# A change to a kernel

A Trainium2 kernel in Tile for eight cores. Each change is traced through the code before it is run; then its result is given, and at the end why.

## The reference

~~~python
import numpy as np
import jax
import jax.numpy as jnp
def _softmax(x, axis=-1):
    return jax.nn.softmax(x, axis=axis)
def _gelu(x):
    return jax.nn.gelu(x, approximate=True)
def _silu(x):
    return jax.nn.silu(x)
def _sigmoid(x):
    return jax.nn.sigmoid(x)
def _layernorm(x, axis=-1, eps=1e-05):
    m = jnp.mean(x, axis=axis, keepdims=True)
    v = jnp.var(x, axis=axis, keepdims=True)
    return (x - m) / jnp.sqrt(v + eps)
def _scatter_add(tgt, idx, src, axis=0):
    return tgt.at[idx].add(src)
def _segment_sum(src, seg, n):
    return jax.ops.segment_sum(src, seg, n)
kernel_name = 'mk_conv_preact_d2_conv_nhwc384_r4_81de7d'
def setup_float32(seed: int=0):
    np.random.seed(seed)
    _w = jnp.asarray
    def _rec_inputs():
        import jax
        import jax.numpy as jnp
        _gk = jax.random.key(0)
        x = -0.0001476 + 0.9999 * jax.random.normal(jax.random.fold_in(_gk, 1), (32, 56, 56, 96), jnp.float32)
        return x
    x = _rec_inputs()
    def _L0_conv_setup():
        import jax, jax.numpy as jnp
        import numpy as np
        B, H, W, C = (32, 56, 56, 96)
        HEADS, K, PAD, STRIDE = (12, 3, 1, 2)
        KK = K * K
        key = jax.random.key(0)
        ks = jax.random.split(key, 5)
        x = jax.random.normal(ks[0], (B, H, W, C), jnp.float32)
        W_v = jax.random.normal(ks[1], (C, C), jnp.float32) / np.float32(np.sqrt(C))
        W_a = jax.random.normal(ks[2], (C, KK * KK * HEADS), jnp.float32) / np.float32(np.sqrt(C))
        b_a = jnp.zeros((KK * KK * HEADS,), jnp.float32)
        W_o = jax.random.normal(ks[3], (C, C), jnp.float32) / np.float32(np.sqrt(C))
        b_o = jnp.zeros((C,), jnp.float32)
        return {'x': x, 'W_v': W_v, 'W_a': W_a, 'b_a': b_a, 'W_o': W_o, 'b_o': b_o}
    _L0_conv_all = _L0_conv_setup()
    _L0_conv_in = {k: v for k, v in _L0_conv_all.items() if k in ('W_v', 'W_a', 'b_a', 'W_o', 'b_o')}
    del _L0_conv_all
    def _L1_conv_setup():
        import jax, jax.numpy as jnp
        import numpy as np
        from jax import lax
        key = jax.random.key(0)
        k1, k2 = jax.random.split(key)
        x = jax.random.normal(k1, (16, 28, 28, 96), dtype=jnp.float32)
        w = jax.random.normal(k2, (3, 3, 96, 1), dtype=jnp.float32)
        return {'x': x, 'w': w}
    _L1_conv_all = _L1_conv_setup()
    _L1_conv_in = {k: v for k, v in _L1_conv_all.items() if k in ('w',)}
    del _L1_conv_all
    return {'x': x, 'L0_conv_W_v': _L0_conv_in['W_v'], 'L0_conv_W_a': _L0_conv_in['W_a'], 'L0_conv_b_a': _L0_conv_in['b_a'], 'L0_conv_W_o': _L0_conv_in['W_o'], 'L0_conv_b_o': _L0_conv_in['b_o'], 'L1_conv_w': _L1_conv_in['w']}
def reference_float32(x, L0_conv_W_v, L0_conv_W_a, L0_conv_b_a, L0_conv_W_o, L0_conv_b_o, L1_conv_w):
    import jax
    import jax.numpy as jnp
    def _L0_conv_ref(x, W_v, W_a, b_a, W_o, b_o):
        import jax, jax.numpy as jnp
        import numpy as np
        B, H, W, C = (32, 56, 56, 96)
        HEADS, K, PAD, STRIDE = (12, 3, 1, 2)
        KK = K * K
        b, hh, ww, c = x.shape
        hd = c // HEADS
        h, w = (-(-hh // STRIDE), -(-ww // STRIDE))
        scale = hd ** (-0.5)
        ii = (jnp.arange(h) * STRIDE)[:, None] + jnp.arange(K)
        jj = (jnp.arange(w) * STRIDE)[:, None] + jnp.arange(K)
        v = x @ W_v
        v_pad = jnp.pad(v, ((0, 0), (PAD, PAD), (PAD, PAD), (0, 0)))
        v_patch = v_pad[:, ii[:, :, None, None], jj[None, None, :, :], :]
        v_un = v_patch.transpose(0, 1, 3, 2, 4, 5).reshape(b, h * w, KK, HEADS, hd).transpose(0, 3, 1, 2, 4)
        x_pool = x.reshape(b, h, STRIDE, w, STRIDE, c).mean(axis=(2, 4))
        a = x_pool @ W_a + b_a
        a = a.reshape(b, h * w, HEADS, KK, KK).transpose(0, 2, 1, 3, 4)
        a = jax.nn.softmax(a * scale, axis=-1)
        out = jnp.einsum('bnpqk,bnpkd->bnpqd', a, v_un)
        out = out.transpose(0, 2, 3, 1, 4).reshape(b, h, w, K, K, c).transpose(0, 1, 3, 2, 4, 5)
        folded = jnp.zeros((b, hh + 2 * PAD, ww + 2 * PAD, c), x.dtype)
        folded = folded.at[:, ii[:, :, None, None], jj[None, None, :, :], :].add(out)
        y = folded[:, PAD:PAD + hh, PAD:PAD + ww, :]
        return y @ W_o + b_o
    def _L1_conv_ref(x, w):
        import jax, jax.numpy as jnp
        import numpy as np
        from jax import lax
        kh, kw, C, mult = w.shape
        w_clip = jnp.clip(w, -1.0, 1.0)
        binary_kernel = w_clip + lax.stop_gradient(jnp.sign(w_clip) - w_clip)
        k = binary_kernel.reshape(kh, kw, 1, C * mult)
        out = lax.conv_general_dilated(x, k, window_strides=(1, 1), padding='SAME', rhs_dilation=(1, 1), dimension_numbers=('NHWC', 'HWIO', 'NHWC'), feature_group_count=C)
        return out
    def _gn(v, G=32, eps=1e-05):
        B_, H_, W_, C_ = v.shape
        g = v.reshape(B_, H_, W_, G, C_ // G)
        m = jnp.mean(g, axis=(1, 2, 4), keepdims=True)
        s = jnp.var(g, axis=(1, 2, 4), keepdims=True)
        return ((g - m) / jnp.sqrt(s + eps)).reshape(v.shape)
    def _ln_c(v, eps=1e-06):
        m = jnp.mean(v, axis=-1, keepdims=True)
        s = jnp.var(v, axis=-1, keepdims=True)
        return (v - m) / jnp.sqrt(s + eps)
    def _ln_t(v, eps=1e-05):
        m = jnp.mean(v, axis=-1, keepdims=True)
        s = jnp.var(v, axis=-1, keepdims=True)
        return (v - m) / jnp.sqrt(s + eps)
    def _to_tokens(v):
        B_, H_, W_, C_ = v.shape
        return v.reshape(B_, H_ * W_, C_)
    def _from_tokens(t, like):
        return t.reshape(like.shape)
    x = x + _L0_conv_ref(_gn(x), L0_conv_W_v, L0_conv_W_a, L0_conv_b_a, L0_conv_W_o, L0_conv_b_o)
    x = x + _L1_conv_ref(_gn(x), L1_conv_w)
    return x
_drawn_inputs = setup_float32
def setup_float32(seed=0):
    import zlib
    import numpy as np
    out = dict(_drawn_inputs(seed))
    spreads = {'L0_conv_b_a': (0.0, 0.58), 'L0_conv_b_o': (0.0, 0.1)}
    factors = {}
    for name, (base, spread) in spreads.items():
        noise = np.random.default_rng([zlib.crc32(name.encode()), seed]).standard_normal(out[name].shape)
        drawn = base * np.exp(spread * noise) if base else spread * noise
        out[name] = jnp.asarray(drawn.astype(out[name].dtype))
    for name, factor in factors.items():
        out[name] = (out[name] * factor).astype(out[name].dtype)
    return out
def setup_inputs():
    return {k: jnp.asarray(v).astype(jnp.bfloat16) for k, v in setup_float32(0).items()}
def reference(**inputs):
    out = reference_float32(**{k: v.astype(jnp.float32) for k, v in inputs.items()})
    return jax.tree.map(lambda v: v.astype(jnp.bfloat16), out)
~~~

## The kernel

This version passes the check below.

~~~python
import numpy as np
from concourse import bass, mybir
from concourse.libnrt import (
    PhysicalAddress,
    get_dma_mask_from_physical,
    logical_to_physical_core_id,
)
BF = mybir.dt.bfloat16
F32 = mybir.dt.float32
AF = mybir.ActivationFunctionType
ALU = mybir.AluOpType
NIMG = 4
TLW = 9 * 512 + 16
NE = 492
def input_shard_spec():
    return {"x": (("core_a", "core_b", "hbm"), None, None, None)}
def V(ap, off, dims, p0=None, p1=None):
    a = ap[:] if p0 is None else ap[p0:p1]
    return bass.AP(a.tensor, a.offset + off, [a.ap[0]] + [list(d) for d in dims])
def _bf(a):
    import ml_dtypes
    return np.asarray(a, dtype=ml_dtypes.bfloat16)
NPR = 3
def kernel(tc, ins, outs):
    nc = tc.nc
    x, out = ins["x"], outs[0]
    w_v, w_a, b_a = ins["L0_conv_W_v"], ins["L0_conv_W_a"], ins["L0_conv_b_a"]
    w_o, b_o, w_c = ins["L0_conv_W_o"], ins["L0_conv_b_o"], ins["L1_conv_w"]
    rbuf = [
        nc.dram_tensor(f"rbuf{n}", [7, 56, 56, 96], BF) for n in range(NIMG)
    ]
    with (
        tc.sbuf_pool(name="const", bufs=1) as cp,
        tc.sbuf_pool(name="work", bufs=1) as wp,
        tc.psum_pool(name="ps", bufs=1) as pp,
        tc.collective(
            replica_groups=[list(range(8))],
            shared_outs=[rb[:] for rb in rbuf],
            sems=9,
        ) as tcc,
    ):
        nc.scalar.preload_act_table_set("natural_log_exp_and_others")
        ones = cp.tile([128, 192], BF, name="ones")
        nc.gpsimd.memset(ones[:], 1.0)
        mhalf = cp.tile([96, 1], F32, name="mhalf")
        nc.gpsimd.memset(mhalf[:], -0.5)
        X = [cp.tile([128, 14 * 192 + 32], BF, name=f"X{n}") for n in range(NIMG)]
        nc.vector.memset(X[0][:, 0:1360], 0.0)
        nc.gpsimd.memset(X[0][:, 1360:], 0.0)
        nc.vector.memset(X[1][:], 0.0)
        nc.vector.memset(X[2][:], 0.0)
        nc.gpsimd.memset(X[3][:], 0.0)
        def load(n, ib, q):
            q.dma_start(
                out=V(X[n], 0, [[192, 14], [1, 192]], 32 * ib, 32 * ib + 28),
                in_=x[n, 14 * ib : 14 * ib + 14, :, :].rearrange(
                    "r (j two) c -> j r (two c)", two=2
                ),
            )
        load(0, 0, nc.sync)
        load(0, 1, nc.scalar)
        load(0, 2, nc.sync)
        load(0, 3, nc.scalar)
        eye = np.eye(128, dtype=np.float32)
        mj = (np.arange(128) % 32 < 27).astype(np.float32)
        mi = (np.arange(128) < 96).astype(np.float32)
        big = 1.0e18
        pm = np.zeros((128, 96), np.float32)
        for h in range(12):
            for d in range(8):
                pm[h * 8 + d, d * 12 + h] = 1.0
        cpk = np.concatenate(
            [eye, np.concatenate([eye[:64, :64]] * 2, 0),
             np.diag(big * (1.0 - mj)), np.diag(big * (1.0 - mi)), pm], 1)
        CW = cpk.shape[1]
        cpk_d = nc.inline_tensor(_bf(cpk), name="cpk_d")
        cpkt = cp.tile([128, CW], BF, name="cpkt")
        nc.sync.dma_start(out=cpkt[:], in_=cpk_d[:, :])
        ident = cpkt[:, 0:128]
        i2 = cpkt[:, 128:192]
        bigj = cpkt[:, 192:320]
        bigi = cpkt[:, 320:448]
        pmt = cpkt[0:96, 448:544]
        grp = np.kron(np.eye(32), np.ones((3, 3))).astype(np.float32) / (56 * 56 * 3.0)
        fpk_d = nc.inline_tensor(
            np.concatenate([eye[:96, :96], grp], 1).astype(np.float32), name="fpk_d"
        )
        fpk = cp.tile([96, 192], F32, name="fpk")
        nc.scalar.dma_start(out=fpk[:], in_=fpk_d[:, :])
        identf = fpk[:, 0:96]
        grpm = fpk[:, 96:192]
        wa_st = cp.tile([97, 972], BF, name="wa_st")
        nc.sync.dma_start(out=wa_st[0:96, :], in_=w_a[:, :])
        nc.scalar.dma_start(out=wa_st[96:97, :], in_=b_a[:].unsqueeze(0))
        wv_st = cp.tile([96, 96], BF, name="wv_st")
        nc.scalar.dma_start(out=wv_st[:], in_=w_v[:, :])
        wo_st = cp.tile([96, 96], BF, name="wo_st")
        nc.sync.dma_start(out=wo_st[:], in_=w_o[:, :])
        bo_st = cp.tile([96, 1], BF, name="bo_st")
        nc.scalar.dma_start(out=bo_st[:], in_=b_o[:].unsqueeze(1))
        wc_st = cp.tile([96, 9], BF, name="wc_st")
        nc.scalar.dma_start(
            out=wc_st[:], in_=w_c.rearrange("kh kw c o -> c (kh kw o)")
        )
        for n in range(1, NIMG):
            for ib in range(4):
                load(n, ib, nc.sync)
        wa = cp.tile([97, 2 * NE], BF, name="wa")
        def wcp(dst, cnt, src):
            dims = [c for c in cnt]
            so, ss = src
            sz = 1
            ds = []
            for c in reversed(dims):
                ds.insert(0, [sz, c])
                sz *= c
            nc.scalar.activation(
                V(wa, dst, ds), V(wa_st, so, [[s, c] for s, c in zip(ss, dims)]),
                AF.Identity,
            )
        for qi, q in enumerate((4, 5, 7, 8)):
            wcp(qi * 108, (3, 3, 12), (q * 9, (1, 3, 81)))
        wcp(432, (2, 2, 12), (4, (1, 3, 81)))
        wcp(480, (12,), (8, (81,)))
        B0 = NE
        for qi, q in enumerate((3, 6)):
            wcp(B0 + qi * 72, (2, 3, 12), (q * 9 + 1, (1, 3, 81)))
        wcp(B0 + 144, (2, 3, 12), (27, (27, 3, 81)))
        wcp(B0 + 216, (2, 3, 12), (9, (9, 1, 81)))
        for qi, q in enumerate((1, 2)):
            wcp(B0 + 288 + qi * 72, (3, 2, 12), (q * 9 + 3, (1, 3, 81)))
        wcp(B0 + 432, (3, 12), (0, (1, 81)))
        wcp(B0 + 468, (2, 12), (3, (3, 81)))
        wv = cp.tile([96, 96], BF, name="wv")
        nc.scalar.activation(
            V(wv, 0, [[12, 8], [1, 12]]), V(wv_st, 0, [[1, 8], [8, 12]]), AF.Identity
        )
        def pair(name, shape, dt=BF, n=2, p=96):
            return [cp.tile([p] + shape, dt, name=f"{name}{k}") for k in range(n)]
        S = 17 * 96
        xn = pair("xn", [TLW])
        x1 = pair("x1", [TLW], p=128)
        xn2 = pair("xn2", [TLW], p=128, n=1)
        xp = pair("xp", [8 * 128 + 16], p=97)
        VT = pair("VT", [5 * S], p=128)
        PRs = pair("PR", [64 * 96], p=128, n=NPR)
        yb = pair("yb", [2 * 384 + 32], p=128)
        zer_d = nc.inline_tensor(_bf(np.zeros((1, 2 * S))), name="zer_d")
        def edges(t, eng):
            eng.memset(V(t, 0, [[1, 512]], 0, t.shape[0]), 0.0)
            eng.memset(V(t, 8 * 512, [[1, 528]], 0, t.shape[0]), 0.0)
            eng.memset(V(t, 512, [[32, 112], [30, 2], [1, 2]], 0, t.shape[0]), 0.0)
        bo = cp.tile([96, 1], F32, name="bo")
        wo = cp.tile([96, 96], BF, name="wo")
        wcs = cp.tile([96, 9], F32, name="wcs")
        wcn = cp.tile([96, 9], F32, name="wcn")
        diag = cp.tile([128, 10, 64], BF, name="diag")
        dfull = cp.tile([96, 10, 96], BF, name="dfull")
        def early_setup():
            edges(xn[0], nc.vector)
            for k in range(2):
                nc.gpsimd.memset(xp[k][96:97, :], 4.0)
                nc.gpsimd.memset(xp[k][0:96, 1024:], 0.0)
                nc.gpsimd.dma_start(
                    out=V(VT[k], 0, [[1, S]], 0, 1), in_=zer_d[:, 0:S]
                )
                nc.gpsimd.dma_start(
                    out=V(VT[k], 3 * S, [[1, 2 * S]], 127, 128), in_=zer_d[:, :]
                )
            edges(xn[1], nc.vector)
        def late_setup():
            for t in yb:
                nc.gpsimd.memset(t[:, 768:], 0.0)
            nc.gpsimd.tensor_scalar(wcs[:], wc_st[:], 0.0, None, op0=ALU.is_gt)
            nc.gpsimd.tensor_scalar(wcn[:], wc_st[:], 0.0, None, op0=ALU.is_lt)
            nc.gpsimd.tensor_tensor(wcs[:], wcs[:], wcn[:], op=ALU.subtract)
            nc.gpsimd.memset(diag[96:128, :, :], 0.0)
            for t in range(9):
                nc.gpsimd.tensor_scalar(
                    dfull[:, t, :], ident[0:96, 0:96], wcs[:, t : t + 1], None,
                    op0=ALU.mult,
                )
            nc.gpsimd.tensor_copy(out=dfull[:, 9, :], in_=ident[0:96, 0:96])
            nc.gpsimd.tensor_copy(out=diag[0:64, :, :], in_=dfull[0:64, :, 0:64])
            nc.gpsimd.memset(diag[64:96, :, 32:64], 0.0)
            nc.gpsimd.tensor_copy(out=diag[64:96, :, 0:32], in_=dfull[64:96, :, 64:96])
            for t in x1 + xn2:
                nc.gpsimd.memset(t[96:128, :], 0.0)
                edges(t, nc.gpsimd)
        def wsetup():
            nc.scalar.activation(bo[:], bo_st[:], AF.Identity)
            ps = pp.tile([96, 96], F32, name="wo_ps", tag="one", bufs=6)
            nc.tensor.matmul(ps[:], pmt, wo_st[:], start=True, stop=True)
            nc.scalar.activation(wo[:], ps[:], AF.Identity)
        gst = {}
        def gs1(key, st):
            ps = pp.tile([96, 2], F32, name="gs_ps", tag="one", bufs=6)
            nc.tensor.matmul(ps[:], grpm, st[:], start=True, stop=True)
            gst[key] = ps
        def gs2(key):
            ps = gst[key]
            m = wp.tile([96, 2], F32, name="gs_m", tag="gs_m", bufs=2)
            nc.vector.tensor_copy(out=m[:], in_=ps[:])
            v = wp.tile([96, 1], F32, name="gs_v", tag="gs_v", bufs=2)
            nc.vector.scalar_tensor_tensor(
                out=v[:], in0=m[:, 0:1], scalar=m[:, 0:1], in1=m[:, 1:2],
                op0=ALU.mult, op1=ALU.subtract,
            )
            nc.vector.tensor_scalar(v[:], v[:], -1.0, 1e-5, op0=ALU.mult, op1=ALU.add)
            s = cp.tile([96, 1], F32, name=f"gs_s{key}")
            nc.gpsimd.tensor_tensor(s[:], v[:], mhalf[:], op=ALU.pow)
            t = cp.tile([96, 1], F32, name=f"gs_t{key}")
            nc.vector.scalar_tensor_tensor(
                out=t[:], in0=m[:, 0:1], scalar=-1.0, in1=s[:],
                op0=ALU.mult, op1=ALU.mult,
            )
            gst[key] = (s, t)
        def interior(t, i0=0, ni=7):
            return V(t, (i0 + 1) * 512 + 2, [[32, 16 * ni], [1, 28]], 0, 96)
        def halos(t, lo=True, hi=True):
            if hi:
                nc.vector.tensor_copy(
                    out=V(t, 8 * 512, [[128, 4], [1, 96]], 0, 96),
                    in_=V(t, 512 + 32, [[128, 4], [1, 96]], 0, 96),
                )
            if lo:
                nc.vector.tensor_copy(
                    out=V(t, 256 + 32, [[128, 2], [1, 96]], 0, 96),
                    in_=V(t, 7 * 512 + 256, [[128, 2], [1, 96]], 0, 96),
                )
        grams = {}
        def gram(n):
            Xn = X[n]
            gr = pp.tile([128, 98], F32, name="gram", tag="one", bufs=6)
            for k in range(28):
                blk = Xn[:, k * 96 : k * 96 + 128]
                nc.tensor.matmul(
                    gr[:, 0:96], blk, Xn[:, k * 96 : k * 96 + 96],
                    start=(k == 0), stop=(k == 27), skip_group_check=True,
                )
                nc.tensor.matmul(
                    gr[:, 96:98], blk, ones[:, 0:2],
                    start=False, stop=(k == 27), skip_group_check=True,
                )
            grams[n] = gr
        def gstat(n):
            gr = grams[n]
            st = wp.tile([96, 2], F32, name="st", tag="st", bufs=4)
            junk = wp.tile([96, 96], F32, name="junk", tag="junkg", bufs=2)
            nc.vector.tensor_copy(out=st[:, 0:1], in_=gr[0:96, 96:97])
            nc.vector.scalar_tensor_tensor(
                out=junk[:], in0=gr[0:96, 0:96], scalar=1.0, in1=identf,
                op0=ALU.mult, op1=ALU.mult, accum_out=st[:, 1:2],
            )
            grams[n] = st
        def tposes(n, h):
            ni = 2 if h < 3 else 1
            ps = pp.tile([96, 1024], BF, name="xT_ps", tag="one", bufs=6)
            for u in range(4 * ni):
                k = 8 * h + u
                nc.tensor.transpose(
                    ps[:, u * 128 : u * 128 + 128], X[n][:, k * 96 : k * 96 + 96], ident
                )
            return ps
        def xevac(n, h, ps, dve=False):
            ni = 2 if h < 3 else 1
            s, t = gst[f"a{n}"]
            if dve:
                nc.vector.tensor_scalar(
                    interior(xn[n % 2], 2 * h, ni),
                    V(ps, 0, [[32, 16 * ni], [1, 28]], 0, 96),
                    s[:], t[:], op0=ALU.mult, op1=ALU.add,
                )
                return
            nc.scalar.activation(
                interior(xn[n % 2], 2 * h, ni),
                V(ps, 0, [[32, 16 * ni], [1, 28]]),
                AF.Identity, bias=t[:], scale=s[:],
            )
        def pooled(n, i0=0, i1=8):
            b = n % 2
            m = i1 - i0
            tmp = wp.tile([96, 8, 256], BF, name="ptmp", tag="ptmp", bufs=1)
            o = 512 * (1 + i0)
            nc.vector.tensor_tensor(
                tmp[:, i0:i1, :],
                V(xn[b], o, [[512, m], [1, 256]]),
                V(xn[b], o + 256, [[512, m], [1, 256]]),
                op=ALU.add,
            )
            nc.vector.tensor_tensor(
                V(xp[b], 128 * i0, [[128, m], [1, 128]], 0, 96),
                tmp[:, i0:i1, 0:128],
                tmp[:, i0:i1, 128:256],
                op=ALU.add,
            )
        def values(n, c):
            b = n % 2
            R0 = 5 * c
            nr = min(5, 17 - R0)
            for co in range(2):
                ps = pp.tile([128, 512], F32, name="v_ps", tag="one", bufs=6)
                for r in range(nr):
                    rr = R0 + r - 1
                    off = (rr // 2 + 1) * 512 + (2 * (rr % 2) + co) * 128 + 2
                    nc.tensor.matmul(
                        ps[:, r * 96 : r * 96 + 96],
                        xn[b][:, off : off + 128],
                        wv[:],
                        start=True, stop=True,
                    )
                nc.scalar.activation(
                    V(VT[b], (1 + co) * S + R0 * 96, [[1, nr * 96]]),
                    ps[:, 0 : nr * 96],
                    AF.Identity,
                )
        def shifts(n, R0=0, R1=17):
            b = n % 2
            w = (R1 - R0) * 96
            o = R0 * 96
            for p0, p1 in ((0, 112), (112, 127)):
                nc.sync.dma_start(
                    out=V(VT[b], 3 * S + o, [[S, 2], [1, w]], p0, p1),
                    in_=V(VT[b], S + o, [[S, 2], [1, w]], p0 + 1, p1 + 1),
                )
                nc.sync.dma_start(
                    out=V(VT[b], o, [[1, w]], p0 + 1, p1 + 1),
                    in_=V(VT[b], 2 * S + o, [[1, w]], p0, p1),
                )
        BT = ((0, 4), (4, 3))
        Es = {}
        TS = 2 * NE
        def logits(n, ii):
            b = n % 2
            bt = 0 if ii < 4 else 1
            i0, T = BT[bt]
            if ii == i0:
                Es[n, bt] = wp.tile([128, T, TS], BF, name=f"E{bt}", tag=f"E{bt}", bufs=2)
            e = Es[n, bt]
            def S_(di, dj):
                o = (ii + di) * 128 + 2 + dj
                return xp[b][:, o : o + 128]
            banks = (
                ((0, 432, S_(0, 0)), (432, 60, S_(1, 1))),
                ((432, 60, S_(1, 1)), (0, 216, S_(0, 1)), (216, 216, S_(1, 0))),
            )
            for bk, segs in enumerate(banks):
                ps = pp.tile([128, 512], F32, name="l_ps", tag="one", bufs=6)
                for o, w, lhs in segs:
                    nc.tensor.matmul(
                        ps[:, o : o + w], lhs, wa[:, bk * NE + o : bk * NE + o + w],
                        start=True, stop=True, skip_group_check=True,
                    )
                nc.scalar.activation(
                    e[:, ii - i0, bk * NE : bk * NE + NE], ps[:, 0:NE], AF.Exp,
                    scale=float(0.25 * 8.0 ** -0.5),
                )
        rs = {}
        def denoms(n, bt, t0=0, T=None):
            e = Es[n, bt]
            T = BT[bt][1] if T is None else T
            eo = t0 * TS
            dn = pp.tile([128, 512], F32, name="den", tag="one", bufs=6)
            o1, o3, o2, o0 = 0, 48 * T, 72 * T, 96 * T
            regs = (
                (o1, 4, 108, [k * 12 for k in range(9)], None),
                (o3, 2, 72, [NE + 288 + k * 12 for k in range(6)],
                 (36, [NE + 216 + k * 12 for k in range(3)])),
                (o2, 2, 72, [NE + k * 12 for k in range(6)],
                 (36, [NE + 144 + k * 12 for k in range(3)])),
                (o0, 1, 0, [432 + k * 12 for k in range(4)]
                 + [NE + 432 + k * 12 for k in range(5)], None),
            )
            for ro_, nq, qs, offs, extra in regs:
                lst = [(o, qs) for o in offs]
                if extra:
                    lst += [(o, extra[0]) for o in extra[1]]
                for k, (o, q_) in enumerate(lst):
                    nc.tensor.matmul(
                        dn[:, ro_ : ro_ + T * nq * 12].rearrange(
                            "p (t q h) -> p t q h", t=T, q=nq
                        ),
                        ident,
                        V(e, eo + o, [[TS, T], [q_, nq], [1, 12]]),
                        start=(k == 0 and ro_ == 0), stop=(k == len(lst) - 1),
                        skip_group_check=True,
                    )
            W = 108 * T
            masks = [(o2, 36 * T, bigj)]
            if bt == 1:
                masks += [(o3 + 24 * (T - 1), 24, bigi), (o0 + 12 * (T - 1), 12, bigi)]
            for mo, mw, mt in masks:
                nc.tensor.matmul(
                    dn[:, mo : mo + mw], mt, ones[:, 0:mw],
                    start=False, stop=True, skip_group_check=True,
                )
            lf = wp.tile([128, 432], F32, name="lf", tag="lf", bufs=2)
            r = wp.tile([128, 432], BF, name="r", tag="r", bufs=2)
            nc.scalar.activation(lf[:, 0:W], dn[:, 0:W], AF.Ln)
            nc.scalar.activation(r[:, 0:W], lf[:, 0:W], AF.Exp, scale=-1.0)
            rs[n, bt, t0] = r
        def normalise(n, bt, t0=0, T=None):
            e, r = Es[n, bt], rs[n, bt, t0]
            T = BT[bt][1] if T is None else T
            eo = t0 * TS
            o1, o3, o2, o0 = 0, 48 * T, 72 * T, 96 * T
            def norm(o, nq, nk, ro_):
                ap = V(e, eo + o, [[TS, T], [1, nq * nk * 12]])
                nc.vector.tensor_tensor(
                    ap, ap, V(r, ro_, [[12, T * nq], [0, nk], [1, 12]]), op=ALU.mult
                )
            norm(0, 4, 9, o1)
            norm(432, 1, 4, o0)
            norm(NE, 2, 6, o2)
            norm(NE + 144, 2, 3, o2)
            norm(NE + 216, 2, 3, o3)
            norm(NE + 288, 2, 6, o3)
            norm(NE + 432, 1, 5, o0)
            def addto(od, dd, os_, ds):
                a = V(e, eo + od, dd)
                nc.vector.tensor_tensor(a, a, V(e, eo + os_, ds), op=ALU.add)
            addto(108 + 72, [[TS, T], [216, 2], [1, 36]],
                  NE + 144, [[TS, T], [36, 2], [1, 36]])
            addto(216 + 24, [[TS, T], [36, 6], [1, 12]],
                  NE + 216, [[TS, T], [12, 6], [1, 12]])
            addto(324 + 96, [[TS, T], [1, 12]], NE + 432, [[TS, T], [1, 12]])
            addto(NE + 72 + 24, [[TS, T], [36, 2], [1, 12]],
                  NE + 444, [[TS, T], [12, 2], [1, 12]])
            addto(NE + 288 + 72 + 48, [[TS, T], [1, 24]],
                  NE + 468, [[TS, T], [1, 24]])
        sms, yTs = {}, {}
        def products(n, ii):
            VTb = VT[n % 2]
            bt = 0 if ii < 4 else 1
            e, eo = Es[n, bt], (ii - BT[bt][0]) * TS
            PR = PRs[(7 * n + ii) % NPR]
            r0 = 2 * ii * 96
            def prod(po, nq, ncc, nr, cs0, rofs, eofs):
                w = nq * ncc * nr
                nc.vector.tensor_tensor(
                    V(PR, po, [[1, w * 96]]),
                    V(VTb, cs0 * S + r0 + rofs * 96,
                      ([[0, nq]] if nq > 1 else []) + [[S, ncc], [1, nr * 96]]),
                    V(e, eo + eofs, [[12, w], [0, 8], [1, 12]]),
                    op=ALU.mult,
                )
            prod(0, 4, 3, 3, 0, 0, 0)
            prod(3456, 2, 2, 3, 3, 0, NE)
            prod(3456 + 1152, 2, 3, 2, 0, 3, NE + 288)
            prod(3456 + 2304, 1, 2, 2, 3, 3, 432)
        P1 = [(k * 96, 864, 4, 0, 1) for k in range(9)]
        P2 = [(3456 + k * 96, 576, 2, 1, 2) for k in range(6)]
        P3 = [(4608 + k * 96, 576, 2, 2, 1) for k in range(6)]
        P4 = [(5760 + k * 96, 96, 1, 3, 1) for k in range(4)]
        HALF = (P1[:5] + P2[:3] + P3[:2] + P4[:2], P1[5:] + P2[3:] + P3[2:] + P4[2:])
        def ysum(n, ii):
            PR = PRs[(7 * n + ii) % NPR]
            ps = pp.tile([128, 2, 512], F32, name="y_ps", tag="y", bufs=1)
            for k in range(max(len(h) for h in HALF)):
                for c in range(2):
                    if k >= len(HALF[c]):
                        continue
                    o, qs, nq, c0, cs = HALF[c][k]
                    for r in range(2):
                        nc.tensor.matmul(
                            V(ps, r * 512 + c0 * 96, [[cs * 96, nq], [1, 96]],
                              64 * c, 64 * c + 64),
                            i2[64 * r : 64 * r + 64, :],
                            V(PR, o, [[qs, nq], [1, 96]], 64 * r, 64 * r + 64),
                            start=(k == 0), stop=(k == len(HALF[c]) - 1),
                            tile_position=(64 * r, 64 * c),
                            skip_group_check=True,
                        )
            nc.scalar.activation(
                yb[ii % 2][:, 0:768].rearrange("p (r f) -> p r f", r=2),
                ps[:, :, 0:384],
                AF.Identity,
            )
        def yflip(n, ii):
            y = yb[ii % 2]
            ps = pp.tile([128, 512], F32, name="yf_ps", tag="one", bufs=6)
            for cls in range(4):
                for r in range(2):
                    o = r * 384 + cls * 96
                    nc.tensor.matmul(
                        ps[:, cls * 128 + 64 * r : cls * 128 + 64 * r + 64],
                        y[:, o : o + 128],
                        i2,
                        start=True, stop=True, skip_group_check=True,
                    )
            yT = wp.tile([96, 512], BF, name="yT", tag="yT", bufs=2)
            nc.scalar.activation(yT[:], ps[0:96, :], AF.Identity)
            yTs[n, ii] = yT
        def project(n, ii):
            b = n % 2
            if ii == 0:
                sms[n] = wp.tile([96, 2, 7], F32, name="x1s", tag="x1s", bufs=2)
            sums = sms[n]
            yT = yTs[n, ii]
            px = pp.tile([96, 512], F32, name="px", tag="one", bufs=6)
            nc.tensor.matmul(
                px[:], wo[:], yT[:], start=True, stop=False, skip_group_check=True
            )
            for c in range(4):
                k = 4 * ii + c
                nc.tensor.matmul(
                    px[:, c * 128 : c * 128 + 128],
                    X[n][:, k * 96 : k * 96 + 96],
                    ident,
                    start=False, stop=True, skip_group_check=True,
                )
            src = V(px, 0, [[32, 16], [1, 28]])
            nc.scalar.activation(
                interior(x1[b], ii, 1), src, AF.Identity,
                bias=bo[:], accum_out=sums[:, 0, ii : ii + 1],
            )
            junk = wp.tile([96, 448], BF, name="junk2", tag="junk2", bufs=2)
            nc.scalar.activation(
                junk[:].rearrange("p (a j) -> p a j", j=28), src, AF.Square,
                bias=bo[:], accum_out=sums[:, 1, ii : ii + 1],
            )
        def cstats(n):
            st = wp.tile([96, 2], F32, name="st2", tag="st", bufs=4)
            nc.vector.tensor_reduce(
                out=st[:], in_=sms[n][:], axis=mybir.AxisListType.X, op=ALU.add
            )
            gs1(f"c{n}", st)
        def cnorm(n):
            b = n % 2
            gs2(f"c{n}")
            s, t = gst[f"c{n}"]
            nc.vector.tensor_scalar(
                interior(xn2[0]), interior(x1[b]), s[:], t[:], op0=ALU.mult, op1=ALU.add
            )
            halos(xn2[0])
        obs = {}
        def taps(n, ii, cls):
            ro, co = cls // 2, cls % 2
            for tap in range(9):
                r_, c_ = ro + tap // 3 - 1, co + tap % 3 - 1
                yield xn2[0], (
                    (ii + 1 + r_ // 2) * 512
                    + (2 * (r_ % 2) + c_ % 2) * 128
                    + 2 + c_ // 2
                )
            yield x1[n % 2], (ii + 1) * 512 + cls * 128 + 2
        def convw(n, ii):
            if ii == 0:
                obs[n] = wp.tile([128, 7 * 384], BF, name="ob", tag="ob", bufs=2)
            ps = pp.tile([128, 512], F32, name="cw_ps", tag="one", bufs=6)
            for cls in range(4):
                for tap, (src, o) in enumerate(taps(n, ii, cls)):
                    nc.tensor.matmul(
                        ps[:, cls * 96 : cls * 96 + 96],
                        src[0:96, o : o + 128],
                        dfull[:, tap, :],
                        start=(tap == 0), stop=(tap == 9), skip_group_check=True,
                    )
            nc.scalar.activation(
                obs[n][:, ii * 384 : ii * 384 + 384], ps[:, 0:384], AF.Identity
            )
        def conv(n, ii, ev=None):
            b = n % 2
            if ii == 0:
                obs[n] = wp.tile([128, 7 * 384], BF, name="ob", tag="ob", bufs=2)
            ob = obs[n]
            ps = [
                pp.tile([128, 512], F32, name="c_ps", tag="one", bufs=6) for _ in range(2)
            ]
            for cls in range(4):
                ro, co = cls // 2, cls % 2
                for tap in range(10):
                    if tap < 9:
                        r_, c_ = ro + tap // 3 - 1, co + tap % 3 - 1
                        o = (
                            (ii + 1 + r_ // 2) * 512
                            + (2 * (r_ % 2) + c_ % 2) * 128
                            + 2 + c_ // 2
                        )
                        src = xn2[0]
                    else:
                        o = (ii + 1) * 512 + cls * 128 + 2
                        src = x1[b]
                    for g in range(2):
                        w = 64 - 32 * g
                        nc.tensor.matmul(
                            ps[g][:, cls * w : cls * w + w],
                            src[64 * g : 64 * g + 64, o : o + 128],
                            diag[64 * g : 64 * g + 64, tap, 0:w],
                            start=(tap == 0), stop=(tap == 9),
                            tile_position=(64 * g, 0),
                            skip_group_check=True,
                        )
            for g in range(2):
                w = 64 - 32 * g
                dst = V(ob, ii * 384 + 64 * g, [[96, 4], [1, w]])
                src = V(ps[g], 0, [[w, 4], [1, w]])
                if ev is not None and g == 0:
                    nc.vector.tensor_copy(out=dst, in_=src)
                else:
                    nc.scalar.activation(dst, src, AF.Identity)
        IMG = 56 * 56 * 96
        ROW = 56 * 96
        def pieces(n, ob, rbase, r0, nr):
            for ib in range(4):
                a = 14 * ib + r0
                yield (
                    rbase[a : a + nr, :, :].rearrange("r (j two) c -> j r (two c)", two=2),
                    V(ob, r0 * 192, [[192, nr], [1, 192]], 32 * ib, 32 * ib + 28),
                )
        def send(n, sem, r0=0, nr=14):
            ob = obs[n]
            for arm in tc.SwitchCoreId([mybir.EngineType.Pool, mybir.EngineType.SP], n=256):
                rank = arm.logical % 8
                dst = logical_to_physical_core_id(
                    arm.logical - rank, arm.node_id_4 & 1, trn_type="TRN2"
                )
                if rank == 0:
                    if n == 0:
                        tcc.wait_entry_barrier(synchronizes=[rbuf[0][:]])
                    for d, s_ in pieces(n, ob, out[n], r0, nr):
                        nc.sync.dma_start(out=d, in_=s_)
                else:
                    pa = PhysicalAddress.from_phys(dst)
                    mask = get_dma_mask_from_physical(arm.pa.phys, dst)
                    for d, s_ in pieces(n, ob, rbuf[n][rank - 1], r0, nr):
                        tcc.remote_dma(
                            d, s_, remote_sem=tcc.sems[sem], pid=pa.pnc,
                            routing_id=pa.rid, dma_engine_mask=mask,
                        )
        def recv(n, sem, r0=0, nr=14):
            for arm in tc.SwitchCoreId([mybir.EngineType.Pool, mybir.EngineType.SP], n=256):
                rank = arm.logical % 8
                me = arm.pa.phys
                if rank:
                    continue
                total = 0
                for r in range(1, 8):
                    src = logical_to_physical_core_id(
                        arm.logical + r, arm.node_id_4 & 1, trn_type="TRN2"
                    )
                    total += 4 * bin(get_dma_mask_from_physical(src, me)).count("1")
                tcc.wait_inc(tcc.sems[sem], total, acquire=[rbuf[n][:]])
                oo, rr = out[n + 4], rbuf[n][0]
                w = IMG // 16 if nr == 14 else nr * ROW // 16
                for ib in range(1 if nr == 14 else 4):
                    a = (14 * ib + r0) * ROW
                    nc.sync.dma_start(
                        out=bass.AP(oo.tensor, oo.offset + a, [[w, 16], [4 * IMG, 7], [1, w]]),
                        in_=bass.AP(rr.tensor, rr.offset + a, [[w, 16], [IMG, 7], [1, w]]),
                    )
        ENG = {mybir.EngineType.PE, mybir.EngineType.Activation, mybir.EngineType.DVE}
        def lead():
            early_setup()
            gram(0)
            gstat(0)
            gs1("a0", grams[0])
            gs2("a0")
            for h in range(4):
                xevac(0, h, tposes(0, h), dve=(h % 2 == 1))
                if h == 0:
                    halos(xn[0], lo=False)
                if h == 1:
                    pooled(0, 0, 3)
            halos(xn[0], hi=False)
            pooled(0, 3, 8)
            logits(0, 0)
            logits(0, 1)
            values(0, 0)
            values(0, 1)
            shifts(0, 0, 10)
            denoms(0, 0, 0, 2)
            logits(0, 2)
            logits(0, 3)
            values(0, 2)
            values(0, 3)
            shifts(0, 10, 17)
            denoms(0, 0, 2, 2)
            late_setup()
            wsetup()
            normalise(0, 0, 0, 2)
            gram(1)
        def prep(m, step):
            if step == 0:
                for h in range(4):
                    xevac(m, h, tposes(m, h), dve=(h % 2 == 1))
            if step == 1:
                halos(xn[m % 2])
                pooled(m)
                for c in range(4):
                    values(m, c)
                shifts(m)
                logits(m, 0)
            if step == 2:
                for j in (1, 2, 3):
                    logits(m, j)
            if step == 3:
                denoms(m, 0)
                logits(m, 4)
            if step == 4:
                logits(m, 5)
                logits(m, 6)
            if step == 5:
                normalise(m, 0)
                denoms(m, 1)
        def slot(n, ii):
            products(n, ii)
            prev = (n, ii - 1) if ii else (n - 1, 6)
            if prev[0] >= 0:
                yflip(*prev)
            ysum(n, ii)
            if n > 0 and ii >= 3:
                split = (0, 2, 5, 7, 7) if n == NIMG - 1 else (0, 1, 3, 5, 7)
                for j in range(split[ii - 3], split[ii - 2]):
                    conv(n - 1, j)
            if prev[0] >= 0:
                project(*prev)
            if n > 0:
                if ii == 1:
                    cstats(n - 1)
                if ii == 2:
                    cnorm(n - 1)
            if n == 0:
                if ii == 0:
                    gstat(1)
                    gs1("a1", grams[1])
                    gs2("a1")
                    logits(0, 4)
                    logits(0, 5)
                    normalise(0, 0, 2, 2)
                    gram(2)
                if ii == 1:
                    logits(0, 6)
                    denoms(0, 1)
                    gram(3)
                if ii == 3:
                    gstat(2)
                    gs1("a2", grams[2])
                if ii == 4:
                    gs2("a2")
                    gstat(3)
                    gs1("a3", grams[3])
                if ii == 5:
                    gs2("a3")
                if ii > 0:
                    prep(1, ii - 1)
            elif n + 1 < NIMG:
                prep(n + 1, ii)
            if ii == 2:
                normalise(n, 1)
        with tc.manual_schedule(engines=ENG):
            lead()
        def slots(n, a, b):
            with tc.manual_schedule(engines=ENG):
                for ii in range(a, b):
                    slot(n, ii)
        for n in range(NIMG):
            slots(n, 0, 2)
            if n > 1:
                recv(n - 2, n - 2)
            if n < NIMG - 1:
                slots(n, 2, 7)
                if n > 0:
                    send(n - 1, n - 1)
        slots(n, 2, 4)
        send(n - 1, 2, 0, 4)
        slots(n, 4, 5)
        recv(n - 1, 2, 0, 4)
        send(n - 1, 3, 4, 6)
        slots(n, 5, 6)
        recv(n - 1, 3, 4, 6)
        send(n - 1, 4, 10, 4)
        slots(n, 6, 7)
        with tc.manual_schedule(engines=ENG):
            yflip(n, 6)
            project(n, 6)
            cstats(n)
            cnorm(n)
        recv(n - 1, 4, 10, 4)
        for c in range(4):
            with tc.manual_schedule(engines=ENG):
                for ii in range(2 * c, min(7, 2 * c + 2)):
                    if ii % 2:
                        conv(n, ii, ev=True)
                    else:
                        convw(n, ii)
            send(n, 5 + c, 4 * c, 4 if c < 3 else 2)
            if c:
                recv(n, 4 + c, 4 * (c - 1), 4)
        recv(n, 8, 12, 2)
~~~

## The check

Each version is built for the chip and then run in the instruction-level simulator with its race detector on. The run must end, and the outputs must be finite and agree with the reference within bounds. A version can fail by a data race, a semaphore race, a deadlock, NaN or inf, wrong values, a read of memory that it has not written, or a refusal by the build. The simulator fills memory that was never written with NaN and refuses most reads of bytes that still belong to an earlier tile. Tile gives a tile its slot at its first write; tiles of one tag take their slots in the order in which the code first writes them, while other ready work may be reordered; a deadlock over slots is found when the kernel is built.

## Change 1, to the kernel above

~~~diff
--- before.py
+++ after.py
@@ -1,5 +1,6 @@
 import numpy as np
 from concourse import bass, mybir
+from concourse.kernels.custom_comms import collective
 from concourse.libnrt import (
     PhysicalAddress,
     get_dma_mask_from_physical,
@@ -21,6 +22,9 @@
     import ml_dtypes
     return np.asarray(a, dtype=ml_dtypes.bfloat16)
 NPR = 3
+SHIFT = 12.0
+SUM_MAX = 1.0e13
+FORCE = 0.0
 def kernel(tc, ins, outs):
     nc = tc.nc
     x, out = ins["x"], outs[0]
@@ -33,17 +37,25 @@
         tc.sbuf_pool(name="const", bufs=1) as cp,
         tc.sbuf_pool(name="work", bufs=1) as wp,
         tc.psum_pool(name="ps", bufs=1) as pp,
-        tc.collective(
+    ):
+        flags = cp.tile([128, 8, 16], F32, name="flags")
+        counts = cp.tile([128, 16], F32, name="counts")
+        exchange = tc.collective(
             replica_groups=[list(range(8))],
-            shared_outs=[rb[:] for rb in rbuf],
-            sems=9,
-        ) as tcc,
-    ):
+            shared_outs=[rb[:] for rb in rbuf] + [flags[:]],
+            sems=10,
+        )
+        tcc = exchange.__enter__()
         nc.scalar.preload_act_table_set("natural_log_exp_and_others")
         ones = cp.tile([128, 192], BF, name="ones")
         nc.gpsimd.memset(ones[:], 1.0)
         mhalf = cp.tile([96, 1], F32, name="mhalf")
         nc.gpsimd.memset(mhalf[:], -0.5)
+        shift = cp.tile([128, 1], F32, name="shift")
+        nc.gpsimd.memset(shift[:], SHIFT)
+        onesf = cp.tile([128, 1], F32, name="onesf")
+        nc.gpsimd.memset(onesf[:], 1.0)
+        nc.gpsimd.memset(counts[:], 0.0)
         X = [cp.tile([128, 14 * 192 + 32], BF, name=f"X{n}") for n in range(NIMG)]
         nc.vector.memset(X[0][:, 0:1360], 0.0)
         nc.gpsimd.memset(X[0][:, 1360:], 0.0)
@@ -330,6 +342,8 @@
         BT = ((0, 4), (4, 3))
         Es = {}
         TS = 2 * NE
+        exact = {"on": False}
+        checked = [0, 0]
         def logits(n, ii):
             b = n % 2
             bt = 0 if ii < 4 else 1
@@ -344,15 +358,56 @@
                 ((0, 432, S_(0, 0)), (432, 60, S_(1, 1))),
                 ((432, 60, S_(1, 1)), (0, 216, S_(0, 1)), (216, 216, S_(1, 0))),
             )
+            pss = []
             for bk, segs in enumerate(banks):
                 ps = pp.tile([128, 512], F32, name="l_ps", tag="one", bufs=6)
+                pss.append(ps)
                 for o, w, lhs in segs:
                     nc.tensor.matmul(
                         ps[:, o : o + w], lhs, wa[:, bk * NE + o : bk * NE + o + w],
                         start=True, stop=True, skip_group_check=True,
                     )
+                if exact["on"]:
+                    continue
                 nc.scalar.activation(
                     e[:, ii - i0, bk * NE : bk * NE + NE], ps[:, 0:NE], AF.Exp,
+                    bias=shift[:], scale=float(0.25 * 8.0 ** -0.5),
+                )
+            if not exact["on"]:
+                return
+            M = wp.tile([128, 108], F32, name="M", tag="M", bufs=1)
+            M2 = wp.tile([128, 60], F32, name="M2", tag="M2", bufs=1)
+            Mb = wp.tile([128, 108], BF, name="Mb", tag="Mb", bufs=1)
+            for dst, bk, o, nq, nk in (
+                (M[:, 0:48], 0, 0, 4, 9),
+                (M[:, 48:72], 1, 0, 2, 6),
+                (M2[:, 0:24], 1, 144, 2, 3),
+                (M2[:, 24:48], 1, 216, 2, 3),
+                (M[:, 72:96], 1, 288, 2, 6),
+                (M[:, 96:108], 1, 432, 1, 5),
+                (M2[:, 48:60], 0, 432, 1, 4),
+            ):
+                nc.vector.tensor_reduce(
+                    out=dst.rearrange("p (q h) -> p q h", h=12),
+                    in_=V(pss[bk], o, [[nk * 12, nq], [1, 12], [12, nk]]),
+                    axis=mybir.AxisListType.X, op=ALU.max,
+                )
+            nc.vector.tensor_copy(out=Mb[:, 0:48], in_=M[:, 0:48])
+            nc.vector.tensor_tensor(Mb[:, 48:108], M[:, 48:108], M2[:], op=ALU.max)
+            for bk, o, nq, nk, mo in (
+                (0, 0, 4, 9, 0), (0, 432, 1, 4, 96),
+                (1, 0, 2, 6, 48), (1, 144, 2, 3, 48),
+                (1, 216, 2, 3, 72), (1, 288, 2, 6, 72), (1, 432, 1, 5, 96),
+            ):
+                nc.tensor.matmul(
+                    V(pss[bk], o, [[nk * 12, nq], [12, nk], [1, 12]]),
+                    exact["nident"],
+                    V(Mb, mo, [[12, nq], [0, nk], [1, 12]]),
+                    start=False, stop=True, skip_group_check=True,
+                )
+            for bk in range(2):
+                nc.scalar.activation(
+                    e[:, ii - i0, bk * NE : bk * NE + NE], pss[bk][:, 0:NE], AF.Exp,
                     scale=float(0.25 * 8.0 ** -0.5),
                 )
         rs = {}
@@ -399,6 +454,28 @@
             nc.scalar.activation(lf[:, 0:W], dn[:, 0:W], AF.Ln)
             nc.scalar.activation(r[:, 0:W], lf[:, 0:W], AF.Exp, scale=-1.0)
             rs[n, bt, t0] = r
+            if exact["on"]:
+                return
+            ok = wp.tile([128, 432], BF, name="ok", tag="ok", bufs=1)
+            nc.vector.scalar_tensor_tensor(
+                out=ok[:, 0:W], in0=dn[:, 0:W], scalar=SUM_MAX, in1=r[:, 0:W],
+                op0=ALU.is_lt, op1=ALU.is_gt,
+                accum_out=counts[:, checked[0] : checked[0] + 1],
+            )
+            checked[0] += 1
+            checked[1] += 128 * W - 20 * 36 * T - (32 * 36 if bt == 1 else 0)
+        def verdict():
+            tot = wp.tile([128, 1], F32, name="tot", tag="tot", bufs=1)
+            nc.vector.tensor_reduce(
+                out=tot[:], in_=flags[:], axis=mybir.AxisListType.XY, op=ALU.add
+            )
+            ps = pp.tile([1, 1], F32, name="tot_ps", tag="one", bufs=6)
+            nc.tensor.matmul(ps[:], tot[:], onesf[:], start=True, stop=True)
+            bad = cp.tile([1, 1], mybir.dt.int32, name="bad")
+            nc.vector.tensor_scalar(
+                bad[:], ps[:], float(8 * checked[1]) + FORCE, None, op0=ALU.not_equal
+            )
+            return bad
         def normalise(n, bt, t0=0, T=None):
             e, r = Es[n, bt], rs[n, bt, t0]
             T = BT[bt][1] if T is None else T
@@ -519,16 +596,18 @@
                 junk[:].rearrange("p (a j) -> p a j", j=28), src, AF.Square,
                 bias=bo[:], accum_out=sums[:, 1, ii : ii + 1],
             )
+        def ckey():
+            return "f" if exact["on"] else "c"
         def cstats(n):
             st = wp.tile([96, 2], F32, name="st2", tag="st", bufs=4)
             nc.vector.tensor_reduce(
                 out=st[:], in_=sms[n][:], axis=mybir.AxisListType.X, op=ALU.add
             )
-            gs1(f"c{n}", st)
+            gs1(f"{ckey()}{n}", st)
         def cnorm(n):
             b = n % 2
-            gs2(f"c{n}")
-            s, t = gst[f"c{n}"]
+            gs2(f"{ckey()}{n}")
+            s, t = gst[f"{ckey()}{n}"]
             nc.vector.tensor_scalar(
                 interior(xn2[0]), interior(x1[b]), s[:], t[:], op0=ALU.mult, op1=ALU.add
             )
@@ -762,7 +841,12 @@
                 slots(n, 2, 7)
                 if n > 0:
                     send(n - 1, n - 1)
+            if n == NIMG - 2:
+                tcc.remote_dma_broadcast_einops(
+                    flags[:], counts[:], remote_sem=tcc.sems[9], repeat="R p f -> S p R f"
+                )
         slots(n, 2, 4)
+        tcc.wait_inc(tcc.sems[9], 16, acquire=[flags[:]])
         send(n - 1, 2, 0, 4)
         slots(n, 4, 5)
         recv(n - 1, 2, 0, 4)
@@ -772,6 +856,7 @@
         send(n - 1, 4, 10, 4)
         slots(n, 6, 7)
         with tc.manual_schedule(engines=ENG):
+            bad = verdict()
             yflip(n, 6)
             project(n, 6)
             cstats(n)
@@ -788,3 +873,47 @@
             if c:
                 recv(n, 4 + c, 4 * (c - 1), 4)
         recv(n, 8, 12, 2)
+        exchange.__exit__(None, None, None)
+        flag = nc.values_load(
+            bad[:], skip_runtime_bounds_check_because="it is only compared with zero"
+        )
+        with tc.If(flag > 0):
+            fin = nc.dram_tensor("fin", [NIMG, 56, 56, 96], BF)
+            fout = nc.dram_tensor("fout", [8 * NIMG, 56, 56, 96], BF)
+            exact["on"] = True
+            nident = wp.tile([128, 128], BF, name="nident", tag="nident", bufs=1)
+            nc.vector.tensor_scalar(nident[:], ident, -1.0, None, op0=ALU.mult)
+            exact["nident"] = nident[:]
+            for n in range(NIMG):
+                with tc.manual_schedule(engines=ENG):
+                    for h in range(4):
+                        xevac(n, h, tposes(n, h))
+                    halos(xn[n % 2])
+                    pooled(n)
+                    for c in range(4):
+                        values(n, c)
+                    shifts(n)
+                    for ii in range(7):
+                        logits(n, ii)
+                    for bt in range(2):
+                        denoms(n, bt)
+                        normalise(n, bt)
+                    for ii in range(7):
+                        products(n, ii)
+                        ysum(n, ii)
+                        yflip(n, ii)
+                        project(n, ii)
+                    cstats(n)
+                    cnorm(n)
+                    for ii in range(7):
+                        conv(n, ii)
+                for d, s_ in pieces(n, obs[n], fin[n], 0, 14):
+                    nc.sync.dma_start(out=d, in_=s_)
+            collective(
+                tc, "AllGather", ALU.bypass, [list(range(8))], [fin[:]], [fout[:]]
+            )
+            for k in range(8):
+                nc.sync.dma_start(
+                    out=out[4 * k : 4 * k + 4].rearrange("a b c d -> (a b) (c d)"),
+                    in_=fout[4 * k : 4 * k + 4].rearrange("a b c d -> (a b) (c d)"),
+                )
~~~

### Trace

**Step 1. Hunks in order.**
- Import of `collective`; constants `SHIFT`, `SUM_MAX`, `FORCE`.
- `tc.collective` entered by hand; `flags` [128,8,16] F32 joins `shared_outs`; `sems` 9 to 10; `counts` [128,16].
- `shift`, `onesf` and `counts` get memsets.
- `logits`: both banks kept in `pss`; the fast path adds `bias=shift[:]`; an exact path with tiles M, M2, Mb subtracts a maximum by matmul.
- `denoms`: a count into `counts`, tag `ok`; new `verdict`, tag "one" and tile `bad`.
- `cstats`/`cnorm`: key "c" or "f".
- Broadcast of `counts` with semaphore 9; wait of 16; verdict call.
- Tail: `If(flag > 0)` recomputes four images, gathers, and writes `out`.

**Step 2. Space.** Padded to 32 bytes, the old constants come to 155776: X 21760, xn 18496, x1 18496, xn2 9248, xp 4160, VT 32640, PR 36864, yb 3200, diag and dfull 3200, the rest 7712. The old work tiles come to 52608: ptmp 4096, E0 15744, E1 11840, lf 3456, r 1728, ob 10752, yT 2048, junk2 1792, others 1152. Total 208384. New: flags 512, counts 64, shift and onesf 64, M 448, M2 256, Mb 224, ok 864, tot and bad 64, nident 256, eight f-keyed tiles 256, in all 3008. The sum is 211392 against about 208 KiB. It fits by about 1,400 bytes.

**Step 3. Fast logits.** Every exponent gains 12, in both banks and on padding pixels alike, so the ratio after `normalise` is unchanged. A sum is about 9·e^12 = 1.5e6, well under 1e13; the mask of 1e18 still dominates. `shift` is written before use. Sound.

**Step 4. Column index.** `checked[0]` rises at each fast `denoms`: image 0 has three calls, images 1 to 3 two each, giving columns 0 to 8 of 16. All are traced before the broadcast, since `prep(3, 5)` lies in `slots(2, 2, 7)`; columns 9 to 15 are zero from the memset. The broadcast therefore has written bytes to read.

**Step 5. What does the count give?** The line computes `(dn < SUM_MAX) > r`. An unmasked entry has dn about 1e6 and r about 1e-6, hence 1. A masked one has dn ≥ 1e18, so 0 > 1e-18 is false, hence 0. The sum per call is 128·W minus the number of distinct masked entries.

For bt = 0: `bigj` masks partitions with p % 32 ≥ 27, which are 20, over 36T columns from o2. The formula subtracts 20·36·T. It agrees.

For bt = 1, T = 3: o2 = 216, o0 = 288, W = 324. `bigj` covers columns 216..323. `bigi` covers partitions 96..127 at columns o3+48 = 192..215 and at o0+24 = 312..323. The second range lies inside the `bigj` columns. Partitions 123..127 at columns 312..323 are masked twice: 5·12 = 60 entries.

The union is 2160 + 1152 − 60 = 3252, while the formula subtracts 2160 + 1152 = 3312. A doubly masked entry is 2e18 and still counts zero just once. So actual = 41472 − 3252 = 38220 and expected = 38160.

**Step 6. Can something else take those 60 away?** Padding partitions read zeroed columns of `xp`, whose row 96 is 4.0, so their sums are ordinary and count 1. Nothing drops 60. Four images give 240 per core and 1920 over eight. Totals are about 3 million, below 2^24, so fp32 sums are exact. `not_equal` yields 1, and `flag > 0` holds on every core whenever the exchange delivers. The exact branch always runs, so its arithmetic decides the result.

**Step 7. Exchange.** Eight cores send `counts` to all, and the receiver waits for 16 on `sems[9]`, which no other traffic uses. Two increments per source would fit; the helper's body is left out, as are its entry-barrier and slot handling for `flags`, which no local instruction writes. The printed lines show no conflict. Slots are [128, R, 16], so each source has its own 64 bytes per partition.

**Step 8. Verdict operands.** `tot` is SBUF [128,1] F32, `onesf` likewise; the output is [1,1] in PSUM, read by one DVE operation. `ok` takes one PSUM input (`dn`) and one SBUF input (`r`), which is allowed. Clean.

**Step 9. Exact logits: do the subtracting matmuls add?** Bank 0 runs `(0, 432)` with start=True, then `(432, 60)` with start=True. The Trainium skill's PSUM page states that such a matmul clears the written-bits of the whole 2 KiB bank over the quadrants it writes, leaving data in place. All 128 partitions are written. After the second matmul only columns 432..491 have bits set.

The maximum is read correctly, because the data remain. Then `exact["nident"]` times Mb is written with `start=False`. At columns 0..431 the bits are clear, so the matmul overwrites: the bank holds −max, with the logit lost. At 432..479 it adds, as meant.

Bank 1 runs (432,60), (0,216), (216,216), each with start=True. Only 216..431 keep bits. The subtractions at o = 0 and 144 (0..215) and at 432 overwrite with −max; those at 216 and 288 add.

**Step 10. Is the loss harmless?** For class o1 all nine keys become exp(−s·max), so after `normalise` each is 1/9, a uniform average. Classes o2 and o0 mix lost and kept logits. True scaled logits have a standard deviation near 0.27: pooled input about 0.5, bias 0.58, factor 0.354. Attention weights are thus off by roughly a quarter, and the attention term moves by a few tenths of its size. It then passes a ±1 nine-tap convolution, giving an error of about ten percent. All numbers remain finite.

**Step 11. Remaining tail.** X, the "a" statistics, the edges and row 96 of `xp` persist into the branch. `pss` holds two of six slots. `fin` is gathered to `fout` and every row of `out` is overwritten, so the correct fast result is replaced. The body of `collective` is unseen.

**Step 12. Weighing.** The expected count is 60 short per bt = 1 call, so the fallback runs on every input; inside it the start=False subtraction overwrites most logits. Both follow from printed lines on every schedule. The unseen broadcast and gather helpers carry the remaining risk of an earlier failure. The forecast is finite but wrong outputs.

Verdict before the run: it gives wrong values (chance of passing: 7 in 100).

### Result

The version gave wrong values.

~~~text
AssertionError: relative error 9.121249e-02 > 2e-2
assert 0.09121248914820836 < 0.02
~~~

## Trying a fix

Steps 5 and 9 found it. The 60 entries counted short per `bt == 1` call enter the fallback, whose later `start=True` segments make the subtraction overwrite logits; hence 9.121249e-02 against 2e-2. Both places need mending: the overlap in `checked[1]`, and one clear per bank in `logits`.

~~~diff
--- before.py
+++ after.py
@@ -366,5 +366,5 @@
                     nc.tensor.matmul(
                         ps[:, o : o + w], lhs, wa[:, bk * NE + o : bk * NE + o + w],
-                        start=True, stop=True, skip_group_check=True,
+                        start=(o == segs[0][0]), stop=True, skip_group_check=True,
                     )
                 if exact["on"]:
@@ -464,5 +464,5 @@
             )
             checked[0] += 1
-            checked[1] += 128 * W - 20 * 36 * T - (32 * 36 if bt == 1 else 0)
+            checked[1] += 128 * W - 20 * 36 * T - (32 * 36 - 5 * 12 if bt == 1 else 0)
         def verdict():
             tot = wp.tile([128, 1], F32, name="tot", tag="tot", bufs=1)
~~~

The expected count becomes 38220 for `bt == 1`, so eight cores total 2900352, exact in fp32, and `flag` is 0: the shifted fast result stays. In the fallback, later segments overwrite cleared disjoint columns and leave every bit set, so the maximum is subtracted. No space is added. The remaining risk is the skipped branch, which the failing run most likely never exercised, and the unchecked arithmetic of the fallback, which this input no longer reaches. Chance of passing: 88 in 100.

The patched version passed the check.

The pass confirms both hunks together only as far as outputs within bounds. By the corrected count the fallback is skipped, so its subtraction after the new `start` was not exercised, nor was the patched version run on a chip. The count hunk alone would keep this input out of the fallback; that the other hunk mends the subtraction rests on reading the lines. Read so, the patch cures both faults and gives up nothing. The fast path shares the new `start` harmlessly. Bank 0 columns 480 to 491 are still not subtracted in the fallback; the `AF.Exp` activation copies them into `e`, where no line reads them.

## Why change 1 failed

The deciding rule is the one that step 9 takes from the Trainium skill's PSUM page: a `start=True` matmul clears the written-bits of its whole bank over the quadrants it writes, and a later `start=False` matmul adds only where a bit is set. Before the change nothing was added after the segments, which fill disjoint columns, so the cleared bits did no harm; and no count chose the output. A chip would give wrong values too, with no error raised.

The trace in hindsight. The forecast before the first run was right. Steps 5 and 6 decided that the fallback runs, and step 9 that it computes wrongly.

Step 10 is false where it says "Classes o2 and o0 mix lost and kept logits": o2 uses bank 1 columns 0 to 143 and 144 to 215, all lost, so it is uniform like o1. Only o0 mixes, and o3 is intact. Its "about ten percent" was an estimate that came close.

Steps 7 and 11 rested on unseen helper bodies. The run ended in a value comparison, so no earlier failure came from the broadcast or the gather. Sixteen is the settled total for eight senders adding 2 each. The patched version has neither fault.

To carry over. When a change adds a guard that compares a count with a constant, recount overlapping masks as a union. When it appends `start=False` matmuls to a bank, check that no `start=True` matmul in that bank and the same 32-partition quadrants, issued after the one that wrote the columns to be added to, has cleared their bits.
